# A change to a kernel

A Trainium2 kernel in raw Bass for eight cores. Each change is traced through the code before it is run; then its result is given, and at the end why.

## The inputs

From the reference program:

~~~python
kernel_name = 'mk_conv_preact_d1_conv_nchw128_79d41f'
_drawn_inputs = setup_inputs
def setup_inputs(seed: int = 0):
    np.random.seed(seed)
    _w = jnp.asarray
    def _rec_inputs():
        import jax
        import jax.numpy as jnp
        _gk = jax.random.key(seed)
        x = -8.268e-05 + 0.9999 * jax.random.normal(jax.random.fold_in(_gk, 1), (8, 128, 224, 224), jnp.float32)
        return x
    x = _rec_inputs()
    def _L0_conv_setup():
        import jax, jax.numpy as jnp
        import numpy as np
        WS = 7
        NUM_HEADS = 4
        key = jax.random.key(seed)
        k1, k2, k3 = jax.random.split(key, 3)
        B, C, H, W = (8, 128, 224, 224)
        x = jax.random.normal(k1, (B, C, H, W), dtype=jnp.float32)
        w_qkv = jax.random.normal(k2, (3 * C, C), dtype=jnp.float32) * C ** (-0.5)
        w_proj = jax.random.normal(k3, (C, C), dtype=jnp.float32) * C ** (-0.5)
        return {'x': x, 'w_qkv': w_qkv, 'w_proj': w_proj}
    _L0_conv_all = _L0_conv_setup()
    _L0_conv_in = {k: v for k, v in _L0_conv_all.items() if k in ('w_qkv', 'w_proj', )}
    del _L0_conv_all
    return {
        "x": x,
        "L0_conv_w_qkv": _L0_conv_in["w_qkv"],
        "L0_conv_w_proj": _L0_conv_in["w_proj"],
    }
def setup_inputs(seed=0):
    import zlib
    import numpy as np
    out = dict(_drawn_inputs(seed))
    spreads = {}
    factors = {}
    for name, (base, spread) in spreads.items():
        noise = np.random.default_rng([zlib.crc32(name.encode()), seed]).standard_normal(out[name].shape)
        drawn = base * np.exp(spread * noise) if base else spread * noise
        out[name] = jnp.asarray(drawn.astype(out[name].dtype))
    for name, factor in factors.items():
        out[name] = (out[name] * factor).astype(out[name].dtype)
    return out
~~~

## The kernel

This version passes the check below.

~~~python
import concourse.bass as bass
from concourse import mybir
from contextlib import ExitStack
FP32 = mybir.dt.float32
FP32R = mybir.dt.float32r
ALU = mybir.AluOpType
ACT = mybir.ActivationFunctionType
AX = mybir.AxisListType
WS = 7
N = WS * WS
NH = 4
GROUPS = 32
EPS = 1e-5
def window_attention_groupnorm_kernel(nc, x, w_qkv_t, w_proj_t, group_mean, out):
    P, PIXELS = x.shape
    C = P
    HD = C // NH
    SCALE = HD ** -0.5
    OCT = 8
    TOK = OCT * N
    UNIT = 2 * OCT
    UTOK = UNIT * N
    NUNIT = PIXELS // UTOK
    PAIRS = UNIT // 2
    PN = PAIRS * N
    HALF = P // 2
    UPS = 2
    STRIP = UPS * UTOK
    STRIPS = PIXELS // STRIP
    SLOTS = STRIPS // 2
    PIECES = STRIP // TOK
    COUNTS = PIXELS // TOK
    SLACK = HALF - N + 1
    BANK = 512
    RING = 2
    EXPS = 4
    assert NUNIT * UTOK == PIXELS and STRIPS * STRIP == PIXELS and STRIPS == 2 * SLOTS
    WARM_COUNT, WARM_MEAN, WARM_COEF = 24, 10, 4
    DEV, SPREAD, GROUP_STEPS = 1, 2, 4
    COEF_STEPS = 2
    ctx = ExitStack()
    with ctx:
        def sb(name, shape, dtype=FP32):
            return ctx.enter_context(nc.sbuf_tensor(name, shape, dtype))
        def pb(name, shape):
            return ctx.enter_context(nc.psum_tensor(name, shape, FP32))
        def sem(name):
            return ctx.enter_context(nc.semaphore(name))
        w_qkv = sb("w_qkv", [P, 3 * C])
        w_proj = sb("w_proj", [P, C])
        w_high = sb("w_high", [P, 2, C], FP32R)
        w_low = sb("w_low", [P, 2, C], FP32R)
        bias = sb("bias", [P, 2])
        group = sb("group", [P, P])
        bn = sb("bn", [P, COUNTS, 6])
        mv = sb("mv", [P, 2])
        minus_mean = sb("minus_mean", [P, 1])
        dev = sb("dev", [P, 1])
        spread = sb("spread", [P, 1])
        gvar = sb("gvar", [P, 1])
        minus_half = sb("minus_half", [P, 1])
        coef = sb("coef", [P, 2])
        pixels = sb("pixels", [P, SLOTS, STRIP])
        xn = sb("xn", [P, 2, UNIT, HALF])
        xn_high = sb("xn_high", [P, 2, UTOK], FP32R)
        xn_low = sb("xn_low", [P, 2, UTOK], FP32R)
        keys = sb("keys", [P, 2, UTOK + SLACK])
        queries = sb("queries", [P, 2, UTOK])
        values = sb("values", [P, RING, PAIRS, C])
        expd = sb("expd", [P, EXPS, NH, PN])
        att = sb("att", [P, RING, NH, PN])
        smax = sb("smax", [P, PN])
        half = sb("half", [P, 2, PN])
        den = sb("den", [P, 2, PN])
        rden = sb("rden", [P, 2, PN])
        att_out = sb("att_out", [P, 2, PAIRS, 2, N])
        ps_s = pb("ps_scores", [P, NH, BANK])
        ps_o = pb("ps_out", [P, 2, BANK])
        ps_even = pb("ps_even", [P, BANK])
        ps_odd = pb("ps_odd", [P, BANK])
        GCOL = BANK - 1
        s_w = sem("weights_loaded")
        s_pad = sem("pads_set")
        s_x = [sem(f"strip_loaded{i}") for i in range(SLOTS)]
        s_piece = [sem(f"last_counted_octet_loaded{i}") for i in range(PIECES)]
        s_st = [sem(f"strip_stored{i}") for i in range(SLOTS)]
        s_bn = sem("strip_counted")
        s_mv = sem("channel_stats_ready")
        s_gm = sem("group_mean_in_psum")
        s_c = sem("group_steps_done")
        s_gv = sem("group_var_in_psum")
        s_cp = sem("coef_steps_done")
        s_wh = sem("weights_high_ready")
        s_wl = sem("weights_low_ready")
        s_bias_ps = sem("bias_in_psum")
        s_bias = sem("bias_copied")
        s_xh = sem("unit_high_ready")
        s_k_ps = sem("octet_k_in_psum")
        s_q_ps = sem("octet_q_in_psum")
        s_v_ps = sem("octet_v_in_psum")
        s_s = sem("scores_in_psum")
        s_max = sem("max_ready")
        s_sub = sem("max_subtracted")
        s_e = sem("exp_ready")
        s_half = sem("half_sums_ready")
        s_den = sem("denominator_ready")
        s_r = sem("reciprocal_ready")
        s_o_ps = sem("attended_in_psum")
        s_p = sem("projected")
        s_low = sem("unit_low_ready")
        s_xn = sem("unit_normalised")
        s_even = sem("even_bank_copied")
        s_odd = sem("odd_bank_copied")
        s_free = sem("scores_used")
        s_att = sem("attention_ready")
        s_o = sem("attended_copied")
        s_res = sem("residual_added")
        def need(eng, semaphore, value):
            if value > 0:
                eng.wait_ge(semaphore, value)
        def plain(ap):
            return ap.bitcast(FP32)
        def octet_pixels(g):
            return pixels[:, g // PIECES % SLOTS, g % PIECES * TOK:(g % PIECES + 1) * TOK]
        def unit_pixels(u):
            return pixels[:, u // UPS % SLOTS, u % UPS * UTOK:(u % UPS + 1) * UTOK]
        def by_window(ap):
            return ap.rearrange("p (w n) -> p w n", n=N)
        def unit_tokens(u):
            return xn[:, u % 2, :, 0:N]
        counted = list(range(SLOTS, STRIPS)) + list(range(SLOTS))
        def loads_before(s):
            return (2 if s < SLOTS else 3) - (s % SLOTS == counted[-1])
        def steps(stages):
            offsets = [offset for _, offset in stages]
            for t in range(-max(offsets), NUNIT - min(offsets)):
                for stage, offset in stages:
                    if 0 <= t + offset < NUNIT:
                        stage(t + offset)
        block = ctx.enter_context(nc.Block())
        @block.sync
        def _(sp):
            def load(s):
                sp.dma_start(pixels[:, s % SLOTS, :],
                             x[:, s * STRIP:(s + 1) * STRIP]).then_inc(s_x[s % SLOTS], 16)
            for n, s in enumerate(counted[:-1]):
                need(sp, s_bn, n - SLOTS + 1)
                load(s)
                if n == 1:
                    sp.dma_start(w_qkv[:, :], w_qkv_t).then_inc(s_w, 16)
                    sp.dma_start(w_proj[:, :], w_proj_t).then_inc(s_w, 16)
                    sp.dma_start(group[:, :], group_mean).then_inc(s_w, 16)
            sp.wait_ge(s_bn, SLOTS)
            for o in range(PIECES):
                g = counted[-1] * PIECES + o
                sp.dma_start(octet_pixels(g), x[:, g * TOK:(g + 1) * TOK]).then_inc(s_piece[o], 16)
            for s in range(STRIPS - 1):
                sp.wait_ge(s_o_ps, (s + 1) * UPS + 1)
                sp.dma_start(out[:, s * STRIP:(s + 1) * STRIP],
                             pixels[:, s % SLOTS, :]).then_inc(s_st[s % SLOTS], 16)
                if 0 < s <= SLOTS:
                    sp.wait_ge(s_st[s - 1], 16)
                    load(s - 1 + SLOTS)
            for u in range(NUNIT - UPS, NUNIT):
                sp.wait_ge(s_o_ps, min(u + 2, NUNIT))
                if u == NUNIT - 1:
                    sp.wait_ge(s_res, 1)
                sp.dma_start(out[:, u * UTOK:(u + 1) * UTOK],
                             unit_pixels(u)).then_inc(s_st[SLOTS - 1], 16)
            for slot in range(SLOTS):
                sp.wait_ge(s_st[slot], 16 * (1 + (UPS if slot == SLOTS - 1 else 1)))
        @block.gpsimd
        def _(pool):
            pool.memset(xn[:, :, :, N:], 0.0).then_inc(s_pad, 1)
            pool.memset(keys[:, :, UTOK:], 0.0).then_inc(s_pad, 1)
            pool.memset(minus_half[:, :], -0.5).then_inc(s_pad, 1)
            pool.wait_ge(s_pad, 3)
            def low_part(u):
                pool.wait_ge(s_xh, u + 1)
                pool.tensor_tensor(xn_low[:, u % RING, :], unit_pixels(u), plain(xn_high[:, u % RING, :]),
                                   ALU.subtract).then_inc(s_low, 1)
            for u in range(RING):
                low_part(u)
            pool.wait_ge(s_c, GROUP_STEPS)
            pool.tensor_tensor(coef[:, 0:1], gvar[:, :], minus_half[:, :], ALU.pow).then_inc(s_cp, 1)
            pool.wait_ge(s_cp, 1)
            pool.tensor_tensor(coef[:, 1:2], minus_mean[:, :], coef[:, 0:1],
                               ALU.mult).then_inc(s_cp, 1)
            def sum_halves(u):
                a = expd[:, u % EXPS, :, :]
                pool.wait_ge(s_e, u + 1)
                need(pool, s_den, u)
                pool.tensor_tensor(half[:, :, :], a[:, 0:2, :], a[:, 2:4, :],
                                   ALU.add).then_inc(s_half, 1)
            def normalise_attention(u):
                pool.wait_ge(s_r, u + 1)
                need(pool, s_o_ps, u - RING + 1)
                pool.tensor_tensor(att[:, u % RING, :, :], expd[:, u % EXPS, :, :],
                                   rden[:, u % 2, :].unsqueeze(1).broadcast_to([P, NH, PN]),
                                   ALU.mult).then_inc(s_att, 1)
            def next_low_part(u):
                if u >= RING:
                    low_part(u)
            steps([(next_low_part, 3), (normalise_attention, -2), (sum_halves, 0)])
        @block.scalar
        def _(act):
            def loaded(u):
                s = u // UPS
                act.wait_ge(s_x[s % SLOTS], 16 * loads_before(s))
            def high_part(u):
                loaded(u)
                need(act, s_q_ps, 2 * (u - RING + 1))
                act.activation(xn_high[:, u % RING, :], unit_pixels(u), ACT.Copy).then_inc(s_xh, 1)
            for u in range(RING):
                high_part(u)
            act.wait_ge(s_w, 48)
            act.wait_ge(s_cp, 1)
            act.activation(w_high[:, :, :].rearrange("p a c -> p (a c)"), w_qkv[:, 0:2 * C],
                           ACT.Copy, scale=coef[:, 0:1]).then_inc(s_wh, 1)
            act.wait_ge(s_cp, COEF_STEPS)
            act.wait_ge(s_bias, 1)
            def next_high_part(u):
                if u >= RING:
                    high_part(u)
            def normalise(u):
                loaded(u)
                need(act, s_v_ps, 2 * (u - RING + 1))
                act.activation(unit_tokens(u), by_window(unit_pixels(u)), ACT.Identity,
                               scale=coef[:, 0:1], bias=coef[:, 1:2]).then_inc(s_xn, 1)
            def copy_q(u, o, ps, copied):
                act.wait_ge(s_q_ps, 2 * u + o + 1)
                need(act, s_s, u - RING + 1)
                act.activation(queries[:, u % RING, o * TOK:(o + 1) * TOK], ps[:, 0:TOK],
                               ACT.Identity, bias=bias[:, 0:1]).then_inc(copied, 1)
            def copy_k(u, o, ps, copied):
                act.wait_ge(s_k_ps, 2 * u + o + 1)
                need(act, s_s, u - RING + 1)
                act.activation(keys[:, u % RING, o * TOK:(o + 1) * TOK], ps[:, 0:TOK],
                               ACT.Identity, bias=bias[:, 1:2]).then_inc(copied, 1)
            def copy_v(u, o, ps, copied):
                act.wait_ge(s_v_ps, 2 * u + o + 1)
                need(act, s_o_ps, u - RING + 1)
                act.activation(values[:, u % RING, o * PAIRS // 2:(o + 1) * PAIRS // 2, :],
                               ps[:, :].rearrange("p (a c) -> p a c", c=C),
                               ACT.Copy).then_inc(copied, 1)
            def copy_first_k(u):
                copy_k(u, 0, ps_odd, s_odd)
            def copy_first_q(u):
                copy_q(u, 0, ps_even, s_even)
            def copy_second_q(u):
                copy_q(u, 1, ps_odd, s_odd)
            def copy_first_v(u):
                copy_v(u, 0, ps_even, s_even)
            def copy_second_v(u):
                copy_v(u, 1, ps_odd, s_odd)
            def copy_second_k(u):
                copy_k(u, 1, ps_even, s_even)
            def exp(u):
                a = expd[:, u % EXPS, :, :]
                act.wait_ge(s_sub, u + 1)
                act.activation(a, a, ACT.Exp, scale=-SCALE).then_inc(s_e, 1)
            def copy_attended(u):
                act.wait_ge(s_o_ps, u + 1)
                need(act, s_p, u - 1)
                act.activation(att_out[:, u % 2, :, :, :].rearrange("p a j n -> p j a n"),
                               ps_o[:, :, 0:PN].rearrange("p j (a n) -> p j a n", n=N),
                               ACT.Copy).then_inc(s_o, 1)
            steps([(copy_second_k, 0), (copy_second_v, -4), (exp, -2), (copy_attended, -5),
                   (copy_second_q, 0), (next_high_part, 2), (copy_first_v, -3), (copy_first_k, 1),
                   (copy_first_q, 1), (normalise, -2)])
        @block.tensor
        def _(pe):
            def keep_warm(matmuls):
                for _ in range(matmuls):
                    pe.matmul(ps_odd[:, 0:TOK], xn_high[:, 0, 0:C], xn_high[:, 0, 0:TOK],
                              start=True, stop=True)
            pe.wait_ge(s_xh, 1)
            pe.wait_ge(s_bn, STRIPS - 4)
            keep_warm(WARM_COUNT)
            pe.wait_ge(s_bn, STRIPS)
            keep_warm(WARM_MEAN)
            pe.wait_ge(s_w, 48)
            pe.wait_ge(s_mv, 1)
            pe.matmul(ps_o[:, 0, GCOL:GCOL + 1], group[:, :], mv[:, 0:1], start=True,
                      stop=True).then_inc(s_gm, 1)
            pe.wait_ge(s_c, SPREAD)
            pe.matmul(ps_o[:, 0, GCOL:GCOL + 1], group[:, :], spread[:, :], start=True,
                      stop=True).then_inc(s_gv, 1)
            pe.wait_ge(s_pad, 3)
            keep_warm(WARM_COEF)
            pe.wait_ge(s_cp, COEF_STEPS)
            for w in range(2):
                mm = pe.matmul(ps_o[:, 1, GCOL - w:GCOL - w + 1], w_qkv[:, w * C:(w + 1) * C],
                               coef[:, 1:2], start=True, stop=True)
            mm.then_inc(s_bias_ps, 1)
            pe.wait_ge(s_wl, 1)
            def three_passes(ps, w, u, o):
                high = xn_high[:, u % RING, o * TOK:(o + 1) * TOK]
                low = xn_low[:, u % RING, o * TOK:(o + 1) * TOK]
                pe.matmul(ps[:, 0:TOK], w_high[:, w, :], high, start=True, stop=False)
                pe.matmul(ps[:, 0:TOK], w_high[:, w, :], low, start=False, stop=False)
                return pe.matmul(ps[:, 0:TOK], w_low[:, w, :], high, start=False, stop=True)
            def project_v(u, o, ps):
                for a in range(PAIRS // 2):
                    w = o * OCT + 2 * a
                    mm = pe.matmul(ps[:, a * C:(a + 1) * C],
                                   xn[:, u % 2, w:w + 2, :].rearrange("p j n -> p (j n)"),
                                   w_qkv[:, 2 * C:3 * C], start=True, stop=True)
                return mm
            def first_k(u):
                pe.wait_ge(s_low, 1).then_inc(s_low, -1)
                if u > 0:
                    pe.wait_ge(s_odd, 1).then_inc(s_odd, -1)
                three_passes(ps_odd, 1, u, 0).then_inc(s_k_ps, 1)
            def first_q(u):
                if u > 0:
                    pe.wait_ge(s_even, 1).then_inc(s_even, -1)
                three_passes(ps_even, 0, u, 0).then_inc(s_q_ps, 1)
            def second_k(u):
                pe.wait_ge(s_even, 1).then_inc(s_even, -1)
                three_passes(ps_even, 1, u, 1).then_inc(s_k_ps, 1)
            def second_q(u):
                pe.wait_ge(s_odd, 1).then_inc(s_odd, -1)
                three_passes(ps_odd, 0, u, 1).then_inc(s_q_ps, 1)
            def first_v(u):
                pe.wait_ge(s_xn, 1).then_inc(s_xn, -1)
                pe.wait_ge(s_even, 1).then_inc(s_even, -1)
                project_v(u, 0, ps_even).then_inc(s_v_ps, 1)
            def second_v(u):
                pe.wait_ge(s_odd, 1).then_inc(s_odd, -1)
                project_v(u, 1, ps_odd).then_inc(s_v_ps, 1)
            def scores(u):
                if u > 0:
                    pe.wait_ge(s_free, 1).then_inc(s_free, -1)
                for a in range(PAIRS):
                    for j in range(2):
                        t = (2 * a + j) * N
                        for h in range(NH):
                            rows = slice(h * HD, (h + 1) * HD)
                            mm = pe.matmul(ps_s[j * HALF:(j + 1) * HALF, h, a * N:(a + 1) * N],
                                           keys[rows, u % RING, t:t + HALF],
                                           queries[rows, u % RING, t:t + N], start=True, stop=True)
                mm.then_inc(s_s, 1)
            def attend(u):
                if u == NUNIT - 1:
                    pe.wait_ge(s_even, 1).then_inc(s_even, -1)
                    pe.wait_ge(s_odd, 1).then_inc(s_odd, -1)
                pe.wait_ge(s_att, 1).then_inc(s_att, -1)
                if u > 0:
                    pe.wait_ge(s_res, 1).then_inc(s_res, -1)
                for a in range(PAIRS):
                    for j in range(2):
                        rows = slice(j * HALF, j * HALF + N)
                        for h in range(NH):
                            mm = pe.matmul(ps_o[h * HD:(h + 1) * HD, j, a * N:(a + 1) * N],
                                           values[rows, u % RING, a, h * HD:(h + 1) * HD],
                                           att[rows, u % RING, h, a * N:(a + 1) * N],
                                           start=True, stop=True)
                mm.then_inc(s_o_ps, 1)
            def project(u):
                pe.wait_ge(s_o, 1).then_inc(s_o, -1)
                tokens = att_out[:, u % RING, :, :, :].rearrange("p a j n -> p (a j n)")
                for o in range(2):
                    mm = pe.matmul(ps_o[:, o, 0:TOK], w_proj[:, :],
                                   tokens[:, o * TOK:(o + 1) * TOK], start=True, stop=True)
                mm.then_inc(s_p, 1)
            def step(t):
                for stage, offset in ((project, -5), (first_q, 1), (second_v, -3), (second_k, 1),
                                      (scores, 0), (attend, -4), (second_q, 1), (first_v, -2),
                                      (first_k, 2)):
                    if 0 <= t + offset < NUNIT:
                        stage(t + offset)
            FULL = 5
            TURNS = (NUNIT - 2 - FULL) // 2
            for t in range(-2, FULL):
                step(t)
            with pe.Fori(0, TURNS):
                step(FULL)
                step(FULL + 1)
            for t in range(FULL + 2 * TURNS, NUNIT + 5):
                step(t)
        @block.vector
        def _(dve):
            dve.wait_ge(s_pad, 3)
            for n, s in enumerate(counted):
                if n < STRIPS - 1:
                    dve.wait_ge(s_x[s % SLOTS], 16 * (n // SLOTS + 1))
                for o in range(PIECES):
                    if n == STRIPS - 1:
                        dve.wait_ge(s_piece[o], 16)
                    ins = dve.bn_stats(bn[:, n * PIECES + o, :], octet_pixels(s * PIECES + o))
                ins.then_inc(s_bn, 1)
            dve.wait_ge(s_bn, STRIPS)
            dve.bn_aggr(mv[:, :], bn[:, :, :].rearrange("p a t -> p (a t)")).then_inc(s_mv, 1)
            dve.wait_ge(s_mv, 1)
            dve.wait_ge(s_gm, 1)
            dve.tensor_tensor(dev[:, :], mv[:, 0:1], ps_o[:, 0, GCOL:GCOL + 1],
                              ALU.subtract).then_inc(s_c, 1)
            dve.wait_ge(s_c, DEV)
            dve.scalar_tensor_tensor(spread[:, :], dev[:, :], dev[:, :], mv[:, 1:2], ALU.mult,
                                     ALU.add).then_inc(s_c, 1)
            dve.tensor_tensor(minus_mean[:, :], dev[:, :], mv[:, 0:1], ALU.subtract).then_inc(s_c, 1)
            dve.wait_ge(s_gv, 1)
            dve.tensor_scalar(gvar[:, :], ps_o[:, 0, GCOL:GCOL + 1], EPS, None, ALU.add).then_inc(s_c, 1)
            dve.wait_ge(s_wh, 1)
            dve.scalar_tensor_tensor(w_low[:, :, :].rearrange("p a c -> p (a c)"), w_qkv[:, 0:2 * C],
                                     coef[:, 0:1], plain(w_high[:, :, :]).rearrange("p a c -> p (a c)"),
                                     ALU.mult, ALU.subtract).then_inc(s_wl, 1)
            dve.wait_ge(s_bias_ps, 1)
            dve.tensor_scalar(bias[:, 0:1], ps_o[:, 1, GCOL:GCOL + 1], 1.0, None, ALU.mult)
            dve.tensor_scalar(bias[:, 1:2], ps_o[:, 1, GCOL - 1:GCOL], 1.0, None,
                              ALU.mult).then_inc(s_bias, 1)
            def max_of_heads(u):
                dve.wait_ge(s_s, u + 1)
                need(dve, s_sub, u)
                dve.tensor_reduce(smax[:, :], ps_s[:, :, 0:PN].rearrange("p h n -> p n h"), AX.X,
                                  ALU.max).then_inc(s_max, 1)
            def subtract_max(u):
                dve.wait_ge(s_max, u + 1)
                need(dve, s_half, u - EXPS + 3)
                dve.tensor_tensor(expd[:, u % EXPS, :, :],
                                  smax[:, :].unsqueeze(1).broadcast_to([P, NH, PN]),
                                  ps_s[:, :, 0:PN], ALU.subtract).then_inc(s_sub, 1)
                if u < NUNIT - 1:
                    dve.wait_ge(s_sub, u + 1).then_inc(s_free, 1)
            def sum_heads(u):
                dve.wait_ge(s_half, u + 1)
                dve.tensor_tensor(den[:, u % 2, :], half[:, 0, :], half[:, 1, :],
                                  ALU.add).then_inc(s_den, 1)
            def reciprocal(u):
                dve.wait_ge(s_den, u + 1)
                dve.reciprocal(rden[:, u % 2, :], den[:, u % 2, :]).then_inc(s_r, 1)
            def add_residual(u):
                dve.wait_ge(s_p, u + 1)
                px = unit_pixels(u).rearrange("p (o t) -> p o t", o=2)
                dve.tensor_tensor(px, ps_o[:, :, 0:TOK], px, ALU.add).then_inc(s_res, 1)
            steps([(add_residual, -5), (reciprocal, -2), (max_of_heads, 0), (subtract_max, 0), (sum_heads, -1)])
def kernel(x, L0_conv_w_qkv, L0_conv_w_proj):
    import numpy as np
    import concourse.bacc as bacc
    from concourse.bass_utils import run_bass_kernel_spmd
    x = np.asarray(x)
    B, C, H, W = x.shape
    windows = x.reshape(B, C, H // WS, WS, W // WS, WS).transpose(0, 1, 2, 4, 3, 5)
    windows = np.ascontiguousarray(windows).reshape(B, C, H * W)
    size = C // GROUPS
    shared = {
        "w_qkv_t": np.ascontiguousarray(np.asarray(L0_conv_w_qkv).T),
        "w_proj_t": np.ascontiguousarray(np.asarray(L0_conv_w_proj).T),
        "group_mean": np.kron(np.eye(GROUPS, dtype=np.float32),
                              np.full((size, size), 1.0 / size, np.float32)),
    }
    maps = [{"x": windows[b], **shared} for b in range(B)]
    nc = bacc.Bacc("TRN2", target_bir_lowering=False, num_devices=B)
    args = [nc.dram_tensor(n, a.shape, FP32, kind="ExternalInput").ap() for n, a in maps[0].items()]
    out = nc.dram_tensor("out", windows.shape[1:], FP32, kind="ExternalOutput").ap()
    window_attention_groupnorm_kernel(nc, *args, out)
    r = run_bass_kernel_spmd(nc, maps, core_ids=list(range(B)))
    y = np.stack([r.results[b]["out"] for b in range(B)])
    y = y.reshape(B, C, H // WS, W // WS, WS, WS).transpose(0, 1, 2, 4, 3, 5)
    return np.ascontiguousarray(y).reshape(B, C, H, W)
~~~

## The check

Each version is built for the chip and then run in the instruction-level simulator with its race detector on. The run must end, and the outputs must be finite and agree with the reference within bounds. A version can fail by a data race, a semaphore race, a deadlock, NaN or inf, wrong values, a read of memory that it has not written, or a refusal by the build. The simulator fills memory that was never written with NaN and refuses most reads of bytes that still belong to an earlier tile.

## Change 1, to the kernel above

~~~diff
--- before.py
+++ after.py
@@ -34,10 +34,13 @@
     BANK = 512
     RING = 2
     EXPS = 4
+    VALS = 3
     assert NUNIT * UTOK == PIXELS and STRIPS * STRIP == PIXELS and STRIPS == 2 * SLOTS
-    WARM_COUNT, WARM_MEAN, WARM_COEF = 24, 10, 4
-    DEV, SPREAD, GROUP_STEPS = 1, 2, 4
-    COEF_STEPS = 2
+    EARLY = 26
+    EARLY_SHARE, LATE_SHARE = EARLY / STRIPS, (STRIPS - EARLY) / STRIPS
+    WARM_COUNT, WARM_MEAN, WARM_COEF = 10, 3, 2
+    EARLY_STEPS, LATE_STEPS = 2, 4
+    DEV, SPREAD, MINUS_MEAN, GROUP_STEPS = 3, 4, 5, 6
     ctx = ExitStack()
     with ctx:
         def sb(name, shape, dtype=FP32):
@@ -48,30 +51,36 @@
             return ctx.enter_context(nc.semaphore(name))
         w_qkv = sb("w_qkv", [P, 3 * C])
         w_proj = sb("w_proj", [P, C])
-        w_high = sb("w_high", [P, 2, C], FP32R)
-        w_low = sb("w_low", [P, 2, C], FP32R)
-        bias = sb("bias", [P, 2])
-        group = sb("group", [P, P])
-        bn = sb("bn", [P, COUNTS, 6])
+        w_high = sb("w_high", [P, 3, C], FP32R)
+        w_low = sb("w_low", [P, 3, C], FP32R)
+        mv_early = sb("mv_early", [P, 2])
+        mv_share = sb("mv_share", [P, 2])
+        mv_late = sb("mv_late", [P, 2])
         mv = sb("mv", [P, 2])
+        apart = sb("apart", [P, 1])
+        between = sb("between", [P, 1])
+        var = sb("var", [P, 1])
         minus_mean = sb("minus_mean", [P, 1])
         dev = sb("dev", [P, 1])
         spread = sb("spread", [P, 1])
         gvar = sb("gvar", [P, 1])
         minus_half = sb("minus_half", [P, 1])
-        coef = sb("coef", [P, 2])
+        coef = sb("coef", [P, 1])
         pixels = sb("pixels", [P, SLOTS, STRIP])
-        xn = sb("xn", [P, 2, UNIT, HALF])
-        xn_high = sb("xn_high", [P, 2, UTOK], FP32R)
-        xn_low = sb("xn_low", [P, 2, UTOK], FP32R)
+        xn_high = sb("xn_high", [P, RING, UTOK + SLACK], FP32R)
+        xn_low = sb("xn_low", [P, RING, UTOK + SLACK], FP32R)
+        centred = sb("centred", [P, UTOK])
         keys = sb("keys", [P, 2, UTOK + SLACK])
         queries = sb("queries", [P, 2, UTOK])
+        values_made = sb("values_made", [P, VALS, PAIRS, C])
         values = sb("values", [P, RING, PAIRS, C])
         expd = sb("expd", [P, EXPS, NH, PN])
+        bn = expd[:, EXPS - 1, 0:2, :].rearrange("p h n -> p (h n)")[:, 0:6 * COUNTS]
+        group = expd[:, EXPS - 1, 2, 0:P]
         att = sb("att", [P, RING, NH, PN])
         smax = sb("smax", [P, PN])
         half = sb("half", [P, 2, PN])
-        den = sb("den", [P, 2, PN])
+        den = sb("den", [P, PN])
         rden = sb("rden", [P, 2, PN])
         att_out = sb("att_out", [P, 2, PAIRS, 2, N])
         ps_s = pb("ps_scores", [P, NH, BANK])
@@ -85,15 +94,15 @@
         s_piece = [sem(f"last_counted_octet_loaded{i}") for i in range(PIECES)]
         s_st = [sem(f"strip_stored{i}") for i in range(SLOTS)]
         s_bn = sem("strip_counted")
+        s_early = sem("early_stats_steps_done")
         s_mv = sem("channel_stats_ready")
         s_gm = sem("group_mean_in_psum")
         s_c = sem("group_steps_done")
         s_gv = sem("group_var_in_psum")
-        s_cp = sem("coef_steps_done")
+        s_cp = sem("coef_ready")
         s_wh = sem("weights_high_ready")
         s_wl = sem("weights_low_ready")
-        s_bias_ps = sem("bias_in_psum")
-        s_bias = sem("bias_copied")
+        s_xc = sem("unit_centred")
         s_xh = sem("unit_high_ready")
         s_k_ps = sem("octet_k_in_psum")
         s_q_ps = sem("octet_q_in_psum")
@@ -107,8 +116,9 @@
         s_r = sem("reciprocal_ready")
         s_o_ps = sem("attended_in_psum")
         s_p = sem("projected")
+        s_val = sem("values_moved")
+        s_last_v = sem("last_values_copied")
         s_low = sem("unit_low_ready")
-        s_xn = sem("unit_normalised")
         s_even = sem("even_bank_copied")
         s_odd = sem("odd_bank_copied")
         s_free = sem("scores_used")
@@ -120,14 +130,14 @@
                 eng.wait_ge(semaphore, value)
         def plain(ap):
             return ap.bitcast(FP32)
+        def unit_part(split, u):
+            return split[:, u % RING, 0:UTOK]
         def octet_pixels(g):
             return pixels[:, g // PIECES % SLOTS, g % PIECES * TOK:(g % PIECES + 1) * TOK]
         def unit_pixels(u):
             return pixels[:, u // UPS % SLOTS, u % UPS * UTOK:(u % UPS + 1) * UTOK]
         def by_window(ap):
             return ap.rearrange("p (w n) -> p w n", n=N)
-        def unit_tokens(u):
-            return xn[:, u % 2, :, 0:N]
         counted = list(range(SLOTS, STRIPS)) + list(range(SLOTS))
         def loads_before(s):
             return (2 if s < SLOTS else 3) - (s % SLOTS == counted[-1])
@@ -149,7 +159,7 @@
                 if n == 1:
                     sp.dma_start(w_qkv[:, :], w_qkv_t).then_inc(s_w, 16)
                     sp.dma_start(w_proj[:, :], w_proj_t).then_inc(s_w, 16)
-                    sp.dma_start(group[:, :], group_mean).then_inc(s_w, 16)
+                    sp.dma_start(group, group_mean).then_inc(s_w, 16)
             sp.wait_ge(s_bn, SLOTS)
             for o in range(PIECES):
                 g = counted[-1] * PIECES + o
@@ -171,21 +181,20 @@
                 sp.wait_ge(s_st[slot], 16 * (1 + (UPS if slot == SLOTS - 1 else 1)))
         @block.gpsimd
         def _(pool):
-            pool.memset(xn[:, :, :, N:], 0.0).then_inc(s_pad, 1)
+            pool.memset(plain(xn_high[:, :, UTOK:]), 0.0).then_inc(s_pad, 1)
+            pool.memset(plain(xn_low[:, :, UTOK:]), 0.0).then_inc(s_pad, 1)
             pool.memset(keys[:, :, UTOK:], 0.0).then_inc(s_pad, 1)
             pool.memset(minus_half[:, :], -0.5).then_inc(s_pad, 1)
-            pool.wait_ge(s_pad, 3)
+            pool.wait_ge(s_pad, 4)
+            pool.wait_ge(s_c, GROUP_STEPS)
+            pool.tensor_tensor(coef[:, :], gvar[:, :], minus_half[:, :], ALU.pow).then_inc(s_cp, 1)
             def low_part(u):
-                pool.wait_ge(s_xh, u + 1)
-                pool.tensor_tensor(xn_low[:, u % RING, :], unit_pixels(u), plain(xn_high[:, u % RING, :]),
-                                   ALU.subtract).then_inc(s_low, 1)
-            for u in range(RING):
-                low_part(u)
-            pool.wait_ge(s_c, GROUP_STEPS)
-            pool.tensor_tensor(coef[:, 0:1], gvar[:, :], minus_half[:, :], ALU.pow).then_inc(s_cp, 1)
-            pool.wait_ge(s_cp, 1)
-            pool.tensor_tensor(coef[:, 1:2], minus_mean[:, :], coef[:, 0:1],
-                               ALU.mult).then_inc(s_cp, 1)
+                if u > 0:
+                    pool.wait_ge(s_xc, u)
+                    pool.wait_ge(s_xh, u + 1)
+                    need(pool, s_val, 16 * (u - 3))
+                    pool.tensor_tensor(unit_part(xn_low, u), centred[:, :],
+                                       plain(unit_part(xn_high, u)), ALU.subtract).then_inc(s_low, 1)
             def sum_halves(u):
                 a = expd[:, u % EXPS, :, :]
                 pool.wait_ge(s_e, u + 1)
@@ -195,13 +204,12 @@
             def normalise_attention(u):
                 pool.wait_ge(s_r, u + 1)
                 need(pool, s_o_ps, u - RING + 1)
+                if u >= NUNIT - 4:
+                    pool.wait_ge(s_val, 16 * (u + 1))
                 pool.tensor_tensor(att[:, u % RING, :, :], expd[:, u % EXPS, :, :],
                                    rden[:, u % 2, :].unsqueeze(1).broadcast_to([P, NH, PN]),
                                    ALU.mult).then_inc(s_att, 1)
-            def next_low_part(u):
-                if u >= RING:
-                    low_part(u)
-            steps([(next_low_part, 3), (normalise_attention, -2), (sum_halves, 0)])
+            steps([(low_part, 1), (sum_halves, -1), (normalise_attention, -2)])
         @block.scalar
         def _(act):
             def loaded(u):
@@ -209,52 +217,61 @@
                 act.wait_ge(s_x[s % SLOTS], 16 * loads_before(s))
             def high_part(u):
                 loaded(u)
-                need(act, s_q_ps, 2 * (u - RING + 1))
-                act.activation(xn_high[:, u % RING, :], unit_pixels(u), ACT.Copy).then_inc(s_xh, 1)
-            for u in range(RING):
-                high_part(u)
+                need(act, s_v_ps, 2 * (u - RING + 1))
+                act.activation(unit_part(xn_high, u), unit_pixels(u), ACT.Identity,
+                               bias=minus_mean[:, :]).then_inc(s_xh, 1)
+            act.wait_ge(s_c, MINUS_MEAN)
+            high_part(0)
             act.wait_ge(s_w, 48)
             act.wait_ge(s_cp, 1)
-            act.activation(w_high[:, :, :].rearrange("p a c -> p (a c)"), w_qkv[:, 0:2 * C],
-                           ACT.Copy, scale=coef[:, 0:1]).then_inc(s_wh, 1)
-            act.wait_ge(s_cp, COEF_STEPS)
-            act.wait_ge(s_bias, 1)
+            act.activation(w_high[:, :, :].rearrange("p a c -> p (a c)"), w_qkv[:, :],
+                           ACT.Copy, scale=coef[:, :]).then_inc(s_wh, 1)
+            def centre(u):
+                if u > 0:
+                    loaded(u)
+                    if u > 1:
+                        act.wait_ge(s_k_ps, 2 * (u - 1) + 1)
+                    act.activation(centred[:, :], unit_pixels(u), ACT.Identity,
+                                   bias=minus_mean[:, :]).then_inc(s_xc, 1)
             def next_high_part(u):
-                if u >= RING:
+                if u > 0:
                     high_part(u)
-            def normalise(u):
-                loaded(u)
-                need(act, s_v_ps, 2 * (u - RING + 1))
-                act.activation(unit_tokens(u), by_window(unit_pixels(u)), ACT.Identity,
-                               scale=coef[:, 0:1], bias=coef[:, 1:2]).then_inc(s_xn, 1)
             def copy_q(u, o, ps, copied):
                 act.wait_ge(s_q_ps, 2 * u + o + 1)
                 need(act, s_s, u - RING + 1)
                 act.activation(queries[:, u % RING, o * TOK:(o + 1) * TOK], ps[:, 0:TOK],
-                               ACT.Identity, bias=bias[:, 0:1]).then_inc(copied, 1)
+                               ACT.Copy).then_inc(copied, 1)
             def copy_k(u, o, ps, copied):
                 act.wait_ge(s_k_ps, 2 * u + o + 1)
                 need(act, s_s, u - RING + 1)
                 act.activation(keys[:, u % RING, o * TOK:(o + 1) * TOK], ps[:, 0:TOK],
-                               ACT.Identity, bias=bias[:, 1:2]).then_inc(copied, 1)
+                               ACT.Copy).then_inc(copied, 1)
             def copy_v(u, o, ps, copied):
                 act.wait_ge(s_v_ps, 2 * u + o + 1)
-                need(act, s_o_ps, u - RING + 1)
-                act.activation(values[:, u % RING, o * PAIRS // 2:(o + 1) * PAIRS // 2, :],
+                need(act, s_val, 16 * (u - VALS + 1))
+                act.activation(values_made[:, u % VALS, o * PAIRS // 2:(o + 1) * PAIRS // 2, :],
                                ps[:, :].rearrange("p (a c) -> p a c", c=C),
                                ACT.Copy).then_inc(copied, 1)
             def copy_first_k(u):
-                copy_k(u, 0, ps_odd, s_odd)
+                copy_k(u, 0, ps_even, s_even)
             def copy_first_q(u):
-                copy_q(u, 0, ps_even, s_even)
+                copy_q(u, 0, ps_odd, s_odd)
             def copy_second_q(u):
-                copy_q(u, 1, ps_odd, s_odd)
+                copy_q(u, 1, ps_even, s_even)
             def copy_first_v(u):
-                copy_v(u, 0, ps_even, s_even)
+                copy_v(u, 0, ps_even, s_even if u < NUNIT - 1 else s_last_v)
             def copy_second_v(u):
-                copy_v(u, 1, ps_odd, s_odd)
+                copy_v(u, 1, ps_odd, s_odd if u < NUNIT - 1 else s_last_v)
+            def move_values(u):
+                if u < NUNIT - 1:
+                    act.wait_ge(s_q_ps, 2 * (u + 1) + 1)
+                else:
+                    act.wait_ge(s_last_v, 2)
+                need(act, s_o_ps, u - RING + 1)
+                act.dma_start(values[:, u % RING, :, :],
+                              values_made[:, u % VALS, :, :]).then_inc(s_val, 16)
             def copy_second_k(u):
-                copy_k(u, 1, ps_even, s_even)
+                copy_k(u, 1, ps_odd, s_odd)
             def exp(u):
                 a = expd[:, u % EXPS, :, :]
                 act.wait_ge(s_sub, u + 1)
@@ -265,34 +282,28 @@
                 act.activation(att_out[:, u % 2, :, :, :].rearrange("p a j n -> p j a n"),
                                ps_o[:, :, 0:PN].rearrange("p j (a n) -> p j a n", n=N),
                                ACT.Copy).then_inc(s_o, 1)
-            steps([(copy_second_k, 0), (copy_second_v, -4), (exp, -2), (copy_attended, -5),
-                   (copy_second_q, 0), (next_high_part, 2), (copy_first_v, -3), (copy_first_k, 1),
-                   (copy_first_q, 1), (normalise, -2)])
+            steps([(copy_first_k, 0), (copy_first_q, 0), (centre, 1), (copy_second_q, 0),
+                   (copy_second_k, 0), (next_high_part, 1), (copy_attended, -4), (move_values, -2),
+                   (exp, -1), (copy_first_v, 0), (copy_second_v, 0)])
         @block.tensor
         def _(pe):
             def keep_warm(matmuls):
                 for _ in range(matmuls):
-                    pe.matmul(ps_odd[:, 0:TOK], xn_high[:, 0, 0:C], xn_high[:, 0, 0:TOK],
+                    pe.matmul(ps_odd[:, 0:2 * C], w_qkv[:, 0:C], w_qkv[:, 0:2 * C],
                               start=True, stop=True)
-            pe.wait_ge(s_xh, 1)
+            pe.wait_ge(s_w, 48)
             pe.wait_ge(s_bn, STRIPS - 4)
             keep_warm(WARM_COUNT)
             pe.wait_ge(s_bn, STRIPS)
             keep_warm(WARM_MEAN)
-            pe.wait_ge(s_w, 48)
             pe.wait_ge(s_mv, 1)
-            pe.matmul(ps_o[:, 0, GCOL:GCOL + 1], group[:, :], mv[:, 0:1], start=True,
+            pe.matmul(ps_o[:, 0, GCOL:GCOL + 1], group, mv[:, 0:1], start=True,
                       stop=True).then_inc(s_gm, 1)
             pe.wait_ge(s_c, SPREAD)
-            pe.matmul(ps_o[:, 0, GCOL:GCOL + 1], group[:, :], spread[:, :], start=True,
+            pe.matmul(ps_o[:, 0, GCOL:GCOL + 1], group, spread[:, :], start=True,
                       stop=True).then_inc(s_gv, 1)
-            pe.wait_ge(s_pad, 3)
             keep_warm(WARM_COEF)
-            pe.wait_ge(s_cp, COEF_STEPS)
-            for w in range(2):
-                mm = pe.matmul(ps_o[:, 1, GCOL - w:GCOL - w + 1], w_qkv[:, w * C:(w + 1) * C],
-                               coef[:, 1:2], start=True, stop=True)
-            mm.then_inc(s_bias_ps, 1)
+            pe.wait_ge(s_pad, 4)
             pe.wait_ge(s_wl, 1)
             def three_passes(ps, w, u, o):
                 high = xn_high[:, u % RING, o * TOK:(o + 1) * TOK]
@@ -300,36 +311,41 @@
                 pe.matmul(ps[:, 0:TOK], w_high[:, w, :], high, start=True, stop=False)
                 pe.matmul(ps[:, 0:TOK], w_high[:, w, :], low, start=False, stop=False)
                 return pe.matmul(ps[:, 0:TOK], w_low[:, w, :], high, start=False, stop=True)
+            def window_pair(split, u, w):
+                first = split[:, u % RING, w * N:w * N + HALF]
+                return bass.AP(first.tensor, first.offset, [list(first.ap[0]), [N, 2], [1, HALF]])
             def project_v(u, o, ps):
                 for a in range(PAIRS // 2):
                     w = o * OCT + 2 * a
-                    mm = pe.matmul(ps[:, a * C:(a + 1) * C],
-                                   xn[:, u % 2, w:w + 2, :].rearrange("p j n -> p (j n)"),
-                                   w_qkv[:, 2 * C:3 * C], start=True, stop=True)
+                    high = window_pair(xn_high, u, w)
+                    low = window_pair(xn_low, u, w)
+                    to = ps[:, a * C:(a + 1) * C]
+                    pe.matmul(to, high, w_high[:, 2, :], start=True, stop=False)
+                    pe.matmul(to, high, w_low[:, 2, :], start=False, stop=False)
+                    mm = pe.matmul(to, low, w_high[:, 2, :], start=False, stop=True)
                 return mm
             def first_k(u):
                 pe.wait_ge(s_low, 1).then_inc(s_low, -1)
                 if u > 0:
+                    pe.wait_ge(s_even, 1).then_inc(s_even, -1)
+                three_passes(ps_even, 1, u, 0).then_inc(s_k_ps, 1)
+            def first_q(u):
+                if u > 0:
                     pe.wait_ge(s_odd, 1).then_inc(s_odd, -1)
-                three_passes(ps_odd, 1, u, 0).then_inc(s_k_ps, 1)
-            def first_q(u):
-                if u > 0:
-                    pe.wait_ge(s_even, 1).then_inc(s_even, -1)
-                three_passes(ps_even, 0, u, 0).then_inc(s_q_ps, 1)
+                three_passes(ps_odd, 0, u, 0).then_inc(s_q_ps, 1)
+            def second_q(u):
+                pe.wait_ge(s_even, 1).then_inc(s_even, -1)
+                three_passes(ps_even, 0, u, 1).then_inc(s_q_ps, 1)
             def second_k(u):
-                pe.wait_ge(s_even, 1).then_inc(s_even, -1)
-                three_passes(ps_even, 1, u, 1).then_inc(s_k_ps, 1)
-            def second_q(u):
                 pe.wait_ge(s_odd, 1).then_inc(s_odd, -1)
-                three_passes(ps_odd, 0, u, 1).then_inc(s_q_ps, 1)
+                three_passes(ps_odd, 1, u, 1).then_inc(s_k_ps, 1)
             def first_v(u):
-                pe.wait_ge(s_xn, 1).then_inc(s_xn, -1)
-                pe.wait_ge(s_even, 1).then_inc(s_even, -1)
                 project_v(u, 0, ps_even).then_inc(s_v_ps, 1)
             def second_v(u):
-                pe.wait_ge(s_odd, 1).then_inc(s_odd, -1)
                 project_v(u, 1, ps_odd).then_inc(s_v_ps, 1)
             def scores(u):
+                pe.wait_ge(s_even, 1).then_inc(s_even, -1)
+                pe.wait_ge(s_odd, 1).then_inc(s_odd, -1)
                 if u > 0:
                     pe.wait_ge(s_free, 1).then_inc(s_free, -1)
                 for a in range(PAIRS):
@@ -342,9 +358,6 @@
                                            queries[rows, u % RING, t:t + N], start=True, stop=True)
                 mm.then_inc(s_s, 1)
             def attend(u):
-                if u == NUNIT - 1:
-                    pe.wait_ge(s_even, 1).then_inc(s_even, -1)
-                    pe.wait_ge(s_odd, 1).then_inc(s_odd, -1)
                 pe.wait_ge(s_att, 1).then_inc(s_att, -1)
                 if u > 0:
                     pe.wait_ge(s_res, 1).then_inc(s_res, -1)
@@ -365,51 +378,71 @@
                                    tokens[:, o * TOK:(o + 1) * TOK], start=True, stop=True)
                 mm.then_inc(s_p, 1)
             def step(t):
-                for stage, offset in ((project, -5), (first_q, 1), (second_v, -3), (second_k, 1),
-                                      (scores, 0), (attend, -4), (second_q, 1), (first_v, -2),
-                                      (first_k, 2)):
+                for stage, offset in ((first_k, 0), (first_q, 0), (second_q, 0), (second_k, 0),
+                                      (attend, -4), (scores, 0), (first_v, 0), (second_v, 0),
+                                      (project, -4)):
                     if 0 <= t + offset < NUNIT:
                         stage(t + offset)
             FULL = 5
-            TURNS = (NUNIT - 2 - FULL) // 2
-            for t in range(-2, FULL):
+            TURNS = (NUNIT - FULL) // 2
+            for t in range(FULL):
                 step(t)
             with pe.Fori(0, TURNS):
                 step(FULL)
                 step(FULL + 1)
-            for t in range(FULL + 2 * TURNS, NUNIT + 5):
+            for t in range(FULL + 2 * TURNS, NUNIT + 4):
                 step(t)
         @block.vector
         def _(dve):
-            dve.wait_ge(s_pad, 3)
+            dve.wait_ge(s_pad, 4)
+            def aggregate(to, first, last):
+                return dve.bn_aggr(to, bn[:, 6 * first * PIECES:6 * last * PIECES])
             for n, s in enumerate(counted):
                 if n < STRIPS - 1:
                     dve.wait_ge(s_x[s % SLOTS], 16 * (n // SLOTS + 1))
                 for o in range(PIECES):
                     if n == STRIPS - 1:
                         dve.wait_ge(s_piece[o], 16)
-                    ins = dve.bn_stats(bn[:, n * PIECES + o, :], octet_pixels(s * PIECES + o))
+                    ins = dve.bn_stats(bn[:, 6 * (n * PIECES + o):6 * (n * PIECES + o + 1)],
+                                       octet_pixels(s * PIECES + o))
                 ins.then_inc(s_bn, 1)
+                if n == EARLY:
+                    dve.wait_ge(s_bn, EARLY)
+                    aggregate(mv_early[:, :], 0, EARLY).then_inc(s_early, 1)
+                    dve.wait_ge(s_early, 1)
+                    dve.tensor_scalar(mv_share[:, :], mv_early[:, :], EARLY_SHARE, None,
+                                      ALU.mult).then_inc(s_early, 1)
             dve.wait_ge(s_bn, STRIPS)
-            dve.bn_aggr(mv[:, :], bn[:, :, :].rearrange("p a t -> p (a t)")).then_inc(s_mv, 1)
+            aggregate(mv_late[:, :], EARLY, STRIPS).then_inc(s_early, 1)
+            dve.wait_ge(s_early, 3)
+            dve.scalar_tensor_tensor(mv[:, :], mv_late[:, :], LATE_SHARE, mv_share[:, :], ALU.mult,
+                                     ALU.add).then_inc(s_mv, 1)
+            dve.tensor_tensor(apart[:, :], mv_early[:, 0:1], mv_late[:, 0:1],
+                              ALU.subtract).then_inc(s_early, 1)
+            dve.wait_ge(s_early, LATE_STEPS)
+            dve.scalar_tensor_tensor(between[:, :], apart[:, :], EARLY_SHARE * LATE_SHARE, apart[:, :],
+                                     ALU.mult, ALU.mult).then_inc(s_c, 1)
             dve.wait_ge(s_mv, 1)
+            dve.wait_ge(s_c, 1)
+            dve.tensor_tensor(var[:, :], between[:, :], mv[:, 1:2], ALU.add).then_inc(s_c, 1)
             dve.wait_ge(s_gm, 1)
             dve.tensor_tensor(dev[:, :], mv[:, 0:1], ps_o[:, 0, GCOL:GCOL + 1],
                               ALU.subtract).then_inc(s_c, 1)
             dve.wait_ge(s_c, DEV)
-            dve.scalar_tensor_tensor(spread[:, :], dev[:, :], dev[:, :], mv[:, 1:2], ALU.mult,
+            dve.scalar_tensor_tensor(spread[:, :], dev[:, :], dev[:, :], var[:, :], ALU.mult,
                                      ALU.add).then_inc(s_c, 1)
             dve.tensor_tensor(minus_mean[:, :], dev[:, :], mv[:, 0:1], ALU.subtract).then_inc(s_c, 1)
             dve.wait_ge(s_gv, 1)
             dve.tensor_scalar(gvar[:, :], ps_o[:, 0, GCOL:GCOL + 1], EPS, None, ALU.add).then_inc(s_c, 1)
+            dve.wait_ge(s_c, MINUS_MEAN)
+            dve.wait_ge(s_xh, 1)
+            dve.scalar_tensor_tensor(unit_part(xn_low, 0), unit_pixels(0), minus_mean[:, :],
+                                     plain(unit_part(xn_high, 0)), ALU.add,
+                                     ALU.subtract).then_inc(s_low, 1)
             dve.wait_ge(s_wh, 1)
-            dve.scalar_tensor_tensor(w_low[:, :, :].rearrange("p a c -> p (a c)"), w_qkv[:, 0:2 * C],
-                                     coef[:, 0:1], plain(w_high[:, :, :]).rearrange("p a c -> p (a c)"),
+            dve.scalar_tensor_tensor(w_low[:, :, :].rearrange("p a c -> p (a c)"), w_qkv[:, :],
+                                     coef[:, :], plain(w_high[:, :, :]).rearrange("p a c -> p (a c)"),
                                      ALU.mult, ALU.subtract).then_inc(s_wl, 1)
-            dve.wait_ge(s_bias_ps, 1)
-            dve.tensor_scalar(bias[:, 0:1], ps_o[:, 1, GCOL:GCOL + 1], 1.0, None, ALU.mult)
-            dve.tensor_scalar(bias[:, 1:2], ps_o[:, 1, GCOL - 1:GCOL], 1.0, None,
-                              ALU.mult).then_inc(s_bias, 1)
             def max_of_heads(u):
                 dve.wait_ge(s_s, u + 1)
                 need(dve, s_sub, u)
@@ -417,7 +450,7 @@
                                   ALU.max).then_inc(s_max, 1)
             def subtract_max(u):
                 dve.wait_ge(s_max, u + 1)
-                need(dve, s_half, u - EXPS + 3)
+                need(dve, s_den, u - EXPS + 3)
                 dve.tensor_tensor(expd[:, u % EXPS, :, :],
                                   smax[:, :].unsqueeze(1).broadcast_to([P, NH, PN]),
                                   ps_s[:, :, 0:PN], ALU.subtract).then_inc(s_sub, 1)
@@ -425,16 +458,17 @@
                     dve.wait_ge(s_sub, u + 1).then_inc(s_free, 1)
             def sum_heads(u):
                 dve.wait_ge(s_half, u + 1)
-                dve.tensor_tensor(den[:, u % 2, :], half[:, 0, :], half[:, 1, :],
+                dve.tensor_tensor(den[:, :], half[:, 0, :], half[:, 1, :],
                                   ALU.add).then_inc(s_den, 1)
             def reciprocal(u):
                 dve.wait_ge(s_den, u + 1)
-                dve.reciprocal(rden[:, u % 2, :], den[:, u % 2, :]).then_inc(s_r, 1)
+                dve.reciprocal(rden[:, u % 2, :], den[:, :]).then_inc(s_r, 1)
             def add_residual(u):
                 dve.wait_ge(s_p, u + 1)
                 px = unit_pixels(u).rearrange("p (o t) -> p o t", o=2)
                 dve.tensor_tensor(px, ps_o[:, :, 0:TOK], px, ALU.add).then_inc(s_res, 1)
-            steps([(add_residual, -5), (reciprocal, -2), (max_of_heads, 0), (subtract_max, 0), (sum_heads, -1)])
+            steps([(max_of_heads, 0), (subtract_max, 0), (add_residual, -4), (sum_heads, -1),
+                   (reciprocal, -1)])
 def kernel(x, L0_conv_w_qkv, L0_conv_w_proj):
     import numpy as np
     import concourse.bacc as bacc
~~~

### Trace

1. The hunks, in order.
- Constants: VALS=3, EARLY=26, new step numbers.
- Buffers: `xn` and `bias` go; `w_high`/`w_low` hold three weights; `bn` and `group` become views of `expd` slot 3; `xn_high`/`xn_low` get 16 pad columns; `centred` and `values_made` are new; `den` is single.
- Semaphores: `s_early`, `s_xc`, `s_val`, `s_last_v` in; `s_xn`, `s_bias*` out.
- Pool: pads, `coef`, `low_part` from `centred`.
- Scalar: centring, `move_values` by DMA on `s_val`, new order.
- PE: v in three fp32r passes through `window_pair`; banks and order changed.
- Vector: split statistics, `xn_low` of unit 0, new order.

2. Sizes: UTOK=784, NUNIT=64, STRIPS=32, SLOTS=16, COUNTS=128. Bytes per partition: pixels 100352, xn_high+xn_low 12800, centred 3136, keys 6400, queries 6272, values_made 12288, values 8192, expd 25088, att 12544, smax 1568, half 3136, den 1568, rden 3136, att_out 6272, w_qkv 1536, w_proj 512, w_high+w_low 3072. Sum 207872. Thirteen small tensors add 68, or 416 if each takes 32. The result, at most 208288, is below about 212,800. It fits.

3. Does `bn` fit its view? It needs 6*128=768 of 784 columns, and `group` takes 128 of head row 2. Slot 3 is first overwritten by `subtract_max(3)`, long after the last `group` matmul (`s_gv`) and `bn_aggr`. Closed.

4. Statistics. `s_early` reaches 1 (early), 2 (share), 3 (late), 4 (apart). `s_c`: between 1, var 2, dev 3, spread 4, minus_mean 5, gvar 6. PE waits for 4, Scalar for 5, Pool for 6, as the constants say. The shares 26/32 and 6/32, plus their product times the squared difference of means, give the pooled variance. Closed.

5. Start of the units. `high_part(0)` signals `s_xh`; Vector writes `xn_low` 0 and increments `s_low`. Can Pool's increment for unit 1 meet the first wait on `s_low`? Pool needs `s_xc` 1 from `centre(1)`, which Scalar issues after `copy_first_k(0)`, hence after `first_k(0)` consumed the first increment. No. Later, `centre(u)` waits for `s_k_ps` at 2(u-1)+1, so `first_k(u-1)` has consumed its increment and Pool has read `centred`.

6. `window_pair` for w=14 covers columns 686 to 749 and 735 to 798, inside 800; columns from 784 come from the pad memsets, and PE waits `s_pad` 4. Rows 49 to 63 of each half hold junk that `attend` does not use. Each v group finishes its three passes before the next `start=True` clears the bank's bits, which the Trainium skill says touches bits only. Closed.

7. Banks: even takes first_k, second_q, first_v; odd takes first_q, second_k, second_v. Each k/q write waits for the preceding copy, and `scores(u)` consumes both copies before v. Unit 63's v copies go to `s_last_v`, so nothing is left over. `xn_high` is rewritten after `s_v_ps` 2(u-1), which covers unit u-2; `xn_low` follows through `s_xh`.

8. Step t elsewhere: Pool `low_part(t+1)`, `sum_halves(t-1)`, `normalise_attention(t-2)`; PE `attend(t-4)`; Vector `add_residual(t-4)`. Each wait names something earlier in the same step, or in a former step; no cycle appears. `expd` slot u%4: `s_den` at u-1 means `sum_halves(u-2)` completed, queued after `normalise_attention(u-4)`. `den` is rewritten after `reciprocal(u-1)` on the strict FIFO Vector queue. TURNS=29; the loop covers steps 5 to 62, and PE uses only modulo 2. Closed.

9. Data of `move_values(u)`: it waits `s_q_ps` 2(u+1)+1; `first_k(u+1)` and `first_q(u+1)` consumed both v copies, so `values_made` is complete. `s_o_ps` at u-1 frees `values[u%2]`. Closed.

10. `s_val` itself. Every move does `.then_inc(s_val, 16)`, and the waits are intermediate totals: `need(act, s_val, 16 * (u - VALS + 1))`, `need(pool, s_val, 16 * (u - 3))`, and 16(u+1) for the last four units. Can two moves be in flight together? Scalar in step t issues `move_values(t-2)` and later waits in `copy_first_v(t)` for 16(t-2).
- t=2: move 0 is issued; `copy_v(2)` waits for nothing.
- t=3: before move 1, the waits are `s_k_ps`, `s_q_ps`, `s_v_ps`, `s_o_ps`. `low_part(3)` asked `s_val` for 0. Nothing has waited for move 0 to land, yet move 1 is issued. Then `copy_first_v(3)` waits `s_val` >= 16, with up to 32 increments coming from two transfers.
- t=20: `low_part(20)` proved 272, which is moves 0 to 16, and `copy_v(19)` the same. Move 17, issued in step 19, is unproved when move 18 goes out. Then `copy_v(20)` waits for 288, meaning move 17.

11. Does another wait close this? `copy_attended(t-4)` needs `attend(t-4)`, behind `first_k(t)`, hence `low_part(t)`, hence 16(t-3): moves up to t-4 only. Move t-3 stays unproved. Neither does the queue order them: the Trainium skill's DMA page states that completion is not FIFO per issuing engine, and that with two DMAs on one semaphore the later one's early engine completions can fill the count.

12. Consequence at t=3: some of move 1's increments can meet the 16 that `copy_first_v(3)` takes for move 0, and it overwrites `values_made[0]`, which move 0 may still read. `low_part(4)`, waiting for 16, carries the same doubt to `attend(0)`, the reader of `values[0]`. The other DMA semaphores separate their transfers (`s_x`, `s_piece`, and `s_st` up to the last two stores) or wait for the total (`s_w` 48, and `s_st` at the end).

13. Weighing. Space, banks, statistics and the queues' progress close. What remains is step 10: from unit 3 on, intermediate thresholds on `s_val` can be met by increments of two unordered DMAs. The semaphore ambiguity comes first; the data hazard on `values_made` follows from it. The doubt left is whether the detector treats transfers of one issuing queue as ordered. The forecast is a semaphore race.

Verdict before the run: it fails with a semaphore race (chance of passing: 30 in 100).

### Result

The version was refused by the build.

~~~text
AssertionError: matmul: the stationary operand (lhsT) lowers to [[1600, 128], [49, 2], [1, 64]], which must be a [K, M] pattern with exactly one free dimension (got 3 dims including the partition dim); slice or rearrange lhsT so its free dims merge (the compiler back end: "RHS AP can only have one free dimension")
  line 389, in _: step(t)
  line 385, in step: stage(t + offset)
  line 343, in first_v: project_v(u, 0, ps_even).then_inc(s_v_ps, 1)
  line 323, in project_v: pe.matmul(to, high, w_high[:, 2, :], start=True, stop=False)
~~~

## Trying a fix

The message refuses `high` as stationary operand: [[1600, 128], [49, 2], [1, 64]] has row step 1600 (RING*(784+16)) and two free dimensions. `window_pair` builds it with `[N, 2], [1, HALF]`; step 49 is shorter than run 64, so they cannot merge. `low` has the same shape. A repair needs one free run, yet the second window at row 64, where `attend` reads it. Columns w*49 to w*49+97 form one run giving rows 0 to 97; `move_values` can carry rows 49 to 97 to 64 to 112. Two 64-column matmuls would need float32r outputs starting at partition 64, a less certain form. Each move becomes two DMAs, so its count changes to 32; one semaphore per `values_made` slot also cures the ambiguous thresholds of step 10.

~~~diff
--- before.py
+++ after.py
@@ -117,5 +117,5 @@
         s_o_ps = sem("attended_in_psum")
         s_p = sem("projected")
-        s_val = sem("values_moved")
+        s_val = [sem(f"values_moved{i}") for i in range(VALS)]
         s_last_v = sem("last_values_copied")
         s_low = sem("unit_low_ready")
@@ -131,4 +131,7 @@
         def plain(ap):
             return ap.bitcast(FP32)
+        def need_moved(eng, u):
+            if u >= 0:
+                eng.wait_ge(s_val[u % VALS], 32 * (u // VALS + 1))
         def unit_part(split, u):
             return split[:, u % RING, 0:UTOK]
@@ -193,5 +196,5 @@
                     pool.wait_ge(s_xc, u)
                     pool.wait_ge(s_xh, u + 1)
-                    need(pool, s_val, 16 * (u - 3))
+                    need_moved(pool, u - 4)
                     pool.tensor_tensor(unit_part(xn_low, u), centred[:, :],
                                        plain(unit_part(xn_high, u)), ALU.subtract).then_inc(s_low, 1)
@@ -206,5 +209,5 @@
                 need(pool, s_o_ps, u - RING + 1)
                 if u >= NUNIT - 4:
-                    pool.wait_ge(s_val, 16 * (u + 1))
+                    need_moved(pool, u)
                 pool.tensor_tensor(att[:, u % RING, :, :], expd[:, u % EXPS, :, :],
                                    rden[:, u % 2, :].unsqueeze(1).broadcast_to([P, NH, PN]),
@@ -249,7 +252,7 @@
             def copy_v(u, o, ps, copied):
                 act.wait_ge(s_v_ps, 2 * u + o + 1)
-                need(act, s_val, 16 * (u - VALS + 1))
-                act.activation(values_made[:, u % VALS, o * PAIRS // 2:(o + 1) * PAIRS // 2, :],
-                               ps[:, :].rearrange("p (a c) -> p a c", c=C),
+                need_moved(act, u - VALS)
+                act.activation(values_made[0:2 * N, u % VALS, o * PAIRS // 2:(o + 1) * PAIRS // 2, :],
+                               ps[0:2 * N, :].rearrange("p (a c) -> p a c", c=C),
                                ACT.Copy).then_inc(copied, 1)
             def copy_first_k(u):
@@ -269,6 +272,7 @@
                     act.wait_ge(s_last_v, 2)
                 need(act, s_o_ps, u - RING + 1)
-                act.dma_start(values[:, u % RING, :, :],
-                              values_made[:, u % VALS, :, :]).then_inc(s_val, 16)
+                for j in range(2):
+                    act.dma_start(values[j * HALF:j * HALF + N, u % RING, :, :],
+                                  values_made[j * N:(j + 1) * N, u % VALS, :, :]).then_inc(s_val[u % VALS], 16)
             def copy_second_k(u):
                 copy_k(u, 1, ps_odd, s_odd)
@@ -313,6 +317,5 @@
                 return pe.matmul(ps[:, 0:TOK], w_low[:, w, :], high, start=False, stop=True)
             def window_pair(split, u, w):
-                first = split[:, u % RING, w * N:w * N + HALF]
-                return bass.AP(first.tensor, first.offset, [list(first.ap[0]), [N, 2], [1, HALF]])
+                return split[:, u % RING, w * N:(w + 2) * N]
             def project_v(u, o, ps):
                 for a in range(PAIRS // 2):
@@ -320,5 +323,5 @@
                     high = window_pair(xn_high, u, w)
                     low = window_pair(xn_low, u, w)
-                    to = ps[:, a * C:(a + 1) * C]
+                    to = ps[0:2 * N, a * C:(a + 1) * C]
                     pe.matmul(to, high, w_high[:, 2, :], start=True, stop=False)
                     pe.matmul(to, high, w_low[:, 2, :], start=False, stop=False)
~~~

Both stationary operands become one 98-column run, and the copies read only the 98 rows written. Two DMAs fill exactly the rows `attend` reads. Move u+3 is issued only after Scalar waited for both DMAs of move u, so each total of 32 is unambiguous, for Pool's waits too. Space is unchanged and two semaphores are added. Risks are a build rule for float32r with 98 columns or for the bitcast pad memsets, and an ordering fault elsewhere that the refusal hid. Chance of passing: 77 in 100.

The patched version failed with a data race.

~~~text
RaceCondition: Single-core race (core 0)
WRITE(den) without proper synchronization with prior op READ(den) which is DVE instruction #455, but this WRITE is only synchronized with DVE instructions through #454.
Prior Instruction I-5410 : DVE Reciprocal wait:S[denominator_ready]>=63 out=[dt.float32@rden_set:[[784, 128], [1, 392]]] in=[dt.float32@den_set:[[392, 128], [1, 392]]]  update:S[reciprocal_ready]++1
Current Instruction I-5414 : DVE TensorTensor wait:S[half_sums_ready]>=64 out=[dt.float32@den_set:[[392, 128], [1, 392]]] in=[dt.float32@half_set:[[784, 128], [1, 392]], dt.float32@half_set+392:[[784, 128], [1, 392]]] op=AluOpType.add  update:S[denominator_ready]++1
~~~

### A second try, on top of the first

The first fault is gone: the build accepts the 98-column operands and the run reaches Vector's last units; another fault that the refusal hid now shows. Change 1 made `den` single, so `sum_heads(63)` (wait `half_sums_ready` >= 64) overwrites what `reciprocal(62)` (wait `denominator_ready` >= 63) reads. Step 8 leaned on the Vector queue for this, but queue order proves no completion. Before t=64, `max_of_heads` and `subtract_max` stood between them, and their waits on `s_max` and `s_sub`, counted after the reciprocal, proved it finished. At t=64 both stages are absent; only `add_residual(60)` intervenes, with a wait on `s_p`. The write needs the reciprocal's own count: `s_r` at u before `sum_heads(u)`. Bringing back two `den` buffers would undo a choice of the change.

~~~diff
--- before.py
+++ after.py
@@ -461,4 +461,5 @@
                     dve.wait_ge(s_sub, u + 1).then_inc(s_free, 1)
             def sum_heads(u):
+                need(dve, s_r, u)
                 dve.wait_ge(s_half, u + 1)
                 dve.tensor_tensor(den[:, :], half[:, 0, :], half[:, 1, :],
~~~

`s_r` rises only with `reciprocal`, so a total of u proves that `reciprocal(u-1)` has finished reading `den`. That instruction stands earlier in the same queue and needs nothing later, so the wait cannot deadlock. Space is unchanged. The remaining risk is a further fault in steps 64 to 67, where fewer stages separate the instructions, or values out of bounds, which only the end of the run compares. A reading of the tail's `att`, `half`, `rden` and `values` waits shows none missing. Chance of passing: 87 in 100.

The patched version passed the check.

The run confirms both repairs in the simulator; the patched version was not run on a chip. They cure the two faults: the wait on `s_r` adds only the missing order, since `den` stays single. The three `s_val` semaphores were never tested alone. Given up is the single DMA per move: by the Trainium skill's DMA page, 49 partitions use 7 engines, not 16. The pads of `xn_high` and `xn_low` now have no reader, so their memsets could go.

## Why change 1 failed

Two rules decide the case, and both come from the messages. A stationary operand must be a [K, M] pattern with one free dimension. A Vector instruction's write needs proof that an earlier Vector instruction's read of the same bytes has finished.

Before change 1, `xn` was `[P, 2, UNIT, HALF]`, and the rearrange in `project_v` merged two padded windows into one run of 128. `den` had two buffers, so `sum_heads(63)` wrote over what `reciprocal(61)` had read, with `max_of_heads(63)` and `subtract_max(63)` and their waits in between.

On a chip. The build refuses this version, so no program exists and nothing reaches a chip.

The trace in hindsight. Step 6 went wrong. It checked columns 686 to 749 and 735 to 798 against 800 and wrote "Closed". It never asked whether a stationary operand may have two free dimensions. The removed v matmul, whose rearrange merged to 128 columns, showed the form in use.

Step 8 went wrong too. It let "the strict FIFO Vector queue" order the rewrite of `den`, and did not look at the end, where the stages whose waits gave the proof have run out.

Step 13 ranked `s_val` first. Steps 10 and 11 argue soundly from the code and the DMA page, but no run tested that fault: the build stopped first, and the patches replaced the semaphore. The list of waits for t=3 in step 10 is inexact: `need` emits no `s_o_ps` wait there, because its value is 0, and the waits on `s_s` and `s_x` are missing. None of these waits for a move, so the argument stands. In the patched version each `values_made` slot has its own semaphore, and `copy_v(u)` waits for both DMAs of move u-3 before move u is issued, so two moves on one semaphore are never in flight together.

To carry over. When a change hands matmul a hand-built access pattern as its stationary operand, check that its free dimensions merge into one, the outer step equal to the inner count times the inner step, besides checking its bounds. When a change makes a double buffer single, look for the wait that proves the last read finished, and look for it in the last steps as well, where stages drop out.
